# Staging the second graph's adjacency matrix in the idle head stack, with its own load semaphore

A Trainium2 kernel in raw Bass, reviewed for correctness before it was run.

## The reference

~~~python
import numpy as np
import jax
import jax.numpy as jnp
def _softmax(x, axis=-1):
    return jax.nn.softmax(x, axis=axis)
def _gelu(x):
    return jax.nn.gelu(x, approximate=True)
def _silu(x):
    return jax.nn.silu(x)
def _sigmoid(x):
    return jax.nn.sigmoid(x)
def _layernorm(x, axis=-1, eps=1e-05):
    m = jnp.mean(x, axis=axis, keepdims=True)
    v = jnp.var(x, axis=axis, keepdims=True)
    return (x - m) / jnp.sqrt(v + eps)
def _scatter_add(tgt, idx, src, axis=0):
    return tgt.at[idx].add(src)
def _segment_sum(src, seg, n):
    return jax.ops.segment_sum(src, seg, n)
kernel_name = 'mk_adj_seq_d2_adj_r2_1f9991'
def setup_inputs(seed: int=0):
    np.random.seed(seed)
    _w = jnp.asarray
    def _rec_inputs():
        import jax
        import jax.numpy as jnp
        _gk = jax.random.key(seed)
        x = 7.22e-05 + 1 * jax.random.normal(jax.random.fold_in(_gk, 1), (16, 512, 256), jnp.float32)
        _a = jax.random.bernoulli(jax.random.fold_in(_gk, 2), 0.0078125, (16, 512, 512))
        _a = jnp.logical_or(_a, jnp.swapaxes(_a, -1, -2))
        _a = jnp.logical_or(_a, jnp.eye(512, dtype=bool))
        adj = _a.astype(jnp.int32)
        return (x, adj)
    x, adj = _rec_inputs()
    def _L0_gnn_setup():
        import jax, jax.numpy as jnp
        import numpy as np
        B, N, E, FF, L = (8, 1024, 256, 128, 2)
        LN_EPS = 1e-05
        SCALE = float(np.sqrt(FF))
        def layer_norm(x, g, b):
            m = jnp.mean(x, axis=-1, keepdims=True)
            v = jnp.mean(jnp.square(x - m), axis=-1, keepdims=True)
            return (x - m) * jax.lax.rsqrt(v + LN_EPS) * g + b
        key = jax.random.key(seed)
        ks = jax.random.split(key, 9)
        s = 0.02
        node_fts = jax.random.normal(ks[0], (B, N, E), jnp.float32)
        rel_edges = jax.random.randint(ks[1], (B, N, N), 0, 2, jnp.int32)
        Wq = jax.random.normal(ks[2], (L, FF, E), jnp.float32) * s
        bq = jnp.zeros((L, FF), jnp.float32)
        Wk = jax.random.normal(ks[3], (L, FF, E), jnp.float32) * s
        bk = jnp.zeros((L, FF), jnp.float32)
        Wc = jax.random.normal(ks[4], (L, E, E), jnp.float32) * s
        ln_g = jnp.ones((L, E), jnp.float32)
        ln_b = jnp.zeros((L, E), jnp.float32)
        return {'node_fts': node_fts, 'rel_edges': rel_edges, 'Wq': Wq, 'bq': bq, 'Wk': Wk, 'bk': bk, 'Wc': Wc, 'ln_g': ln_g, 'ln_b': ln_b}
    _L0_gnn_all = _L0_gnn_setup()
    _L0_gnn_in = {k: v for k, v in _L0_gnn_all.items() if k in ('Wq', 'bq', 'Wk', 'bk', 'Wc', 'ln_g', 'ln_b')}
    del _L0_gnn_all
    def _L1_gnn_setup():
        import jax, jax.numpy as jnp
        import numpy as np
        B, N, D, H = (4, 1024, 256, 8)
        HD = D // H
        EPS = 1e-05
        key = jax.random.key(seed)
        ks = jax.random.split(key, 12)
        x = jax.random.normal(ks[0], (B, N, D), dtype=jnp.float32)
        adj = jax.random.randint(ks[1], (B, N, N), 0, 2, dtype=jnp.int32)
        adj = jnp.maximum(adj, jnp.eye(N, dtype=jnp.int32)[None, :, :])
        s = 1.0 / np.sqrt(D)
        Wq = jax.random.uniform(ks[2], (D, D), jnp.float32, -s, s)
        bq = jnp.zeros((D,), jnp.float32)
        Wk = jax.random.uniform(ks[3], (D, D), jnp.float32, -s, s)
        bk = jnp.zeros((D,), jnp.float32)
        Wv = jax.random.uniform(ks[4], (D, D), jnp.float32, -s, s)
        bv = jnp.zeros((D,), jnp.float32)
        Wo = jax.random.uniform(ks[5], (D, D), jnp.float32, -s, s)
        bo = jnp.zeros((D,), jnp.float32)
        gamma = jnp.ones((D,), jnp.float32)
        beta = jnp.zeros((D,), jnp.float32)
        return {'x': x, 'adj': adj, 'Wq': Wq, 'bq': bq, 'Wk': Wk, 'bk': bk, 'Wv': Wv, 'bv': bv, 'Wo': Wo, 'bo': bo, 'gamma': gamma, 'beta': beta}
    _L1_gnn_all = _L1_gnn_setup()
    _L1_gnn_in = {k: v for k, v in _L1_gnn_all.items() if k in ('Wq', 'bq', 'Wk', 'bk', 'Wv', 'bv', 'Wo', 'bo', 'gamma', 'beta')}
    del _L1_gnn_all
    return {'x': x, 'adj': adj, 'L0_gnn_Wq': _L0_gnn_in['Wq'], 'L0_gnn_bq': _L0_gnn_in['bq'], 'L0_gnn_Wk': _L0_gnn_in['Wk'], 'L0_gnn_bk': _L0_gnn_in['bk'], 'L0_gnn_Wc': _L0_gnn_in['Wc'], 'L0_gnn_ln_g': _L0_gnn_in['ln_g'], 'L0_gnn_ln_b': _L0_gnn_in['ln_b'], 'L1_gnn_Wq': _L1_gnn_in['Wq'], 'L1_gnn_bq': _L1_gnn_in['bq'], 'L1_gnn_Wk': _L1_gnn_in['Wk'], 'L1_gnn_bk': _L1_gnn_in['bk'], 'L1_gnn_Wv': _L1_gnn_in['Wv'], 'L1_gnn_bv': _L1_gnn_in['bv'], 'L1_gnn_Wo': _L1_gnn_in['Wo'], 'L1_gnn_bo': _L1_gnn_in['bo'], 'L1_gnn_gamma': _L1_gnn_in['gamma'], 'L1_gnn_beta': _L1_gnn_in['beta']}
def reference(x, adj, L0_gnn_Wq, L0_gnn_bq, L0_gnn_Wk, L0_gnn_bk, L0_gnn_Wc, L0_gnn_ln_g, L0_gnn_ln_b, L1_gnn_Wq, L1_gnn_bq, L1_gnn_Wk, L1_gnn_bk, L1_gnn_Wv, L1_gnn_bv, L1_gnn_Wo, L1_gnn_bo, L1_gnn_gamma, L1_gnn_beta):
    import jax
    import jax.numpy as jnp
    def _L0_gnn_ref(node_fts, rel_edges, Wq, bq, Wk, bk, Wc, ln_g, ln_b):
        import jax, jax.numpy as jnp
        import numpy as np
        B, N, E, FF, L = (8, 1024, 256, 128, 2)
        LN_EPS = 1e-05
        SCALE = float(np.sqrt(FF))
        def layer_norm(x, g, b):
            m = jnp.mean(x, axis=-1, keepdims=True)
            v = jnp.mean(jnp.square(x - m), axis=-1, keepdims=True)
            return (x - m) * jax.lax.rsqrt(v + LN_EPS) * g + b
        x = node_fts
        mask = rel_edges == 0
        for k in range(L):
            q = jnp.einsum('bnd,fd->bnf', x, Wq[k]) + bq[k]
            kk = jnp.einsum('bnd,fd->bnf', x, Wk[k]) + bk[k]
            scores = jnp.einsum('bof,bif->boi', q, kk) / SCALE
            scores = jnp.where(mask, -10000000000.0, scores)
            attn = jax.nn.softmax(scores, axis=2)
            attn = jnp.where(mask, 0.0, attn)
            ctx = jnp.einsum('boi,bid->bod', attn, x)
            ctx = jnp.einsum('bnd,ed->bne', ctx, Wc[k])
            x = layer_norm(x + ctx, ln_g[k], ln_b[k])
        return x
    def _L1_gnn_ref(x, adj, Wq, bq, Wk, bk, Wv, bv, Wo, bo, gamma, beta):
        import jax, jax.numpy as jnp
        import numpy as np
        B, N, D, H = (4, 1024, 256, 8)
        HD = D // H
        EPS = 1e-05
        b, n, d = x.shape
        scale = 1.0 / np.sqrt(HD).astype(np.float32)
        q = (x @ Wq + bq).reshape(b, n, H, HD)
        k = (x @ Wk + bk).reshape(b, n, H, HD)
        v = (x @ Wv + bv).reshape(b, n, H, HD)
        scores = jnp.einsum('bnhd,bmhd->bhnm', q, k) * scale
        mask = (adj == 0)[:, None, :, :]
        scores = jnp.where(mask, jnp.float32(-jnp.inf), scores)
        attn = jax.nn.softmax(scores, axis=-1)
        h = jnp.einsum('bhnm,bmhd->bnhd', attn, v).reshape(b, n, d)
        h = h @ Wo + bo
        y = h + x
        mu = jnp.mean(y, axis=-1, keepdims=True)
        var = jnp.mean(jnp.square(y - mu), axis=-1, keepdims=True)
        return (y - mu) * jax.lax.rsqrt(var + EPS) * gamma + beta
    x = _L0_gnn_ref(x, adj, L0_gnn_Wq, L0_gnn_bq, L0_gnn_Wk, L0_gnn_bk, L0_gnn_Wc, L0_gnn_ln_g, L0_gnn_ln_b)
    x = _L1_gnn_ref(x, adj, L1_gnn_Wq, L1_gnn_bq, L1_gnn_Wk, L1_gnn_bk, L1_gnn_Wv, L1_gnn_bv, L1_gnn_Wo, L1_gnn_bo, L1_gnn_gamma, L1_gnn_beta)
    return x
_drawn_inputs = setup_inputs
def setup_inputs(seed=0):
    import zlib
    import numpy as np
    out = dict(_drawn_inputs(seed))
    spreads = {'L0_gnn_bq': (0.0, 0.8),
     'L0_gnn_bk': (0.0, 0.8),
     'L0_gnn_ln_g': (1.0, 0.2),
     'L0_gnn_ln_b': (0.0, 0.1),
     'L1_gnn_bq': (0.0, 0.8),
     'L1_gnn_bk': (0.0, 0.8),
     'L1_gnn_bv': (0.0, 0.1),
     'L1_gnn_bo': (0.0, 0.1),
     'L1_gnn_gamma': (1.0, 0.2),
     'L1_gnn_beta': (0.0, 0.1)}
    factors = {'L0_gnn_Wq': 3.66, 'L0_gnn_Wk': 3.491}
    for name, (base, spread) in spreads.items():
        noise = np.random.default_rng([zlib.crc32(name.encode()), seed]).standard_normal(out[name].shape)
        drawn = base * np.exp(spread * noise) if base else spread * noise
        out[name] = jnp.asarray(drawn.astype(out[name].dtype))
    for name, factor in factors.items():
        out[name] = (out[name] * factor).astype(out[name].dtype)
    return out
~~~

## The kernel before

This version passed the check below.

Parts that the change does not touch are left out, as marked.

~~~python
from contextlib import ExitStack
import concourse.bass as bass
from concourse import mybir
P = 128
NB, N, D = 16, 512, 256
F = 128
H, HD = 8, 32
NT = N // P
DC = D // P
LN_EPS = 1e-5
L0_SCALE = float(F) ** -0.5 / 256
L1_SCALE = float(HD) ** -0.5 / 256
MASKED = -1e33
UP = 16.0
NONE_LEFT = 1e28
SUM_FLOOR = 0.5
LOOP_SLOTS = [("H", 3, "i"), ("H", 4, "i"), ("H", 5, "i"), ("L", 0, "i+2"), ("H", 6, "i"), ("H", 7, "i"),
              ("H", 0, "i+1"), ("H", 1, "i+1"), ("H", 2, "i+1"), ("L", 1, "i+2")]
LOOPS = NB - 2
LOOP_TILES = len(LOOP_SLOTS) * NT
TAIL_SLOTS = [("H", h, "i") for h in range(3, 8)] + [("H", h, "i+1") for h in range(8)]
AHEAD = 4
SBANKS = 3
LOOP_JOBS = [
# ... lines 25 to 43 left out
PRO_BLOCKS = [
# ... lines 45 to 54 left out
TAIL_JOBS = [
# ... lines 56 to 71 left out
PRO_TILES = NT * sum(len(slots) for _, slots, _, _ in PRO_BLOCKS)
PARTS = {"AV": 4, "OG": 3, "R": 1, "N": 1, "S": 1, "B": 1, "W": 1, "M": 1}
DVE_TILES, LAST_DVE_TILES = (3,), (1, 3)
def graph_attention(nc, x, adj, l0, l1, out):
    fp32, fp16, bf16, i32 = mybir.dt.float32, mybir.dt.float16, mybir.dt.bfloat16, mybir.dt.int32
    ALU, ACT = mybir.AluOpType, mybir.ActivationFunctionType
    x_v = x.rearrange("b (t p) d -> b p t d", p=P)
    adj_v = adj.rearrange("b (t p) k -> b p t k", p=P)
    out_v = out.rearrange("b (t p) d -> b p t d", p=P)
    ctx = ExitStack()
    with ctx:
        def sb(name, shape, dt=fp32):
            return ctx.enter_context(nc.sbuf_tensor(name, shape, dt))
        def sem(name):
            return ctx.enter_context(nc.semaphore(name))
# ... lines 87 to 108 left out
        x2 = sb("x2", [P, NT, D])
        adj_t = sb("adj_t", [P, NT // 2, N], i32)
        mask_a0 = sb("mask_a0", [P, NT, N], bf16)
        mask_a1 = sb("mask_a1", [P, NT, N], bf16)
        mask_h = sb("mask_h", [P, NT, N], bf16)
        xs = sb("xs", [P, 2, DC, NT, P], fp16)
        ys = sb("ys", [P, 2, DC, NT, P], fp16)
        xt = sb("xt", [P, 2, 2, DC, N], fp16)
        qt0 = sb("qt0", [P, 2, N], fp16)
        kt0 = sb("kt0", [P, 2, N], fp16)
        xw = sb("xw", [P, 2, NT, D], fp16)
        pt_l = sb("pt_l", [P, 2, NT, N], fp16)
        y_l = sb("y_l", [P, NT, D])
        xt2 = sb("xt2", [P, 2, DC, N], fp16)
        parts = sb("parts", [P, DC, 4, N], fp16)
        stack = sb("stack", [P, H, 2, N], fp16)
        v1 = sb("v1", [P, NT, D])
        pt_h = sb("pt_h", [P, 4, NT, N])
        rb = sb("rb", [P, N])
        ot = sb("ot", [P, 2, N])
        y_f = sb("y_f", [P, NT, D])
        masked_s = sb("masked_s", [P, 4, N])
        probs = sb("probs", [P, 4, N])
        nm_l = sb("nm_l", [P, 2, NT])
        nm_h = sb("nm_h", [P, H, NT])
        sum_l = sb("sum_l", [P, 2, NT])
        sum_h = sb("sum_h", [P, H, NT])
        some_l = sb("some_l", [P, NT])
        r_l = sb("r_l", [P, NT])
        r_h = sb("r_h", [P, 4, NT])
        r_wide = ot[:, 1].rearrange("p (t h d) -> p t h d", t=NT, h=4)
        stats = {s: sb(f"stats_{s}", [P, NT, 6]) for s in "LF"}
        moments = {s: sb(f"moments_{s}", [P, NT, 2]) for s in "LF"}
        minus_mean = {s: sb(f"minus_mean_{s}", [P, NT]) for s in "LF"}
        var_eps = {s: sb(f"var_eps_{s}", [P, NT]) for s in "LF"}
        rstd = {s: sb(f"rstd_{s}", [P, NT]) for s in "LF"}
        shift_wide = rb[:].rearrange("p (l c n) -> p l c n", l=2, c=DC)
        bo1 = ot[:, 1, 0:D]
        adj_spare = mask_h[:].rearrange("p t n -> p (t n)").bitcast(i32).rearrange("p (t n) -> p t n", t=2)
        raw_flat = pt_h[:].rearrange("p h t n -> p (h t n)")
        raw, at = {}, 0
        for name, width in (("wq0", 2 * DC * F), ("wk0", 2 * DC * F), ("wc0", 2 * DC * D),
                            ("wq1", DC * D), ("wk1", DC * D), ("wv1", DC * D)):
            raw[name] = raw_flat[:, at:at + width]
            at += width
        ps_s = [ctx.enter_context(nc.psum_tensor(f"ps_s{n}", [P, N], fp32)) for n in range(SBANKS)]
        ps_t = [ctx.enter_context(nc.psum_tensor(f"ps_t{n}", [P, NT, P], fp32)) for n in range(2)]
        ps_j = [ctx.enter_context(nc.psum_tensor(f"ps_j{n}", [P, N], fp32)) for n in range(3)]
        bounce = nc.dram_tensor("bounce", [DC, 4, HD, 4, N], fp16).ap()
        weights_in = sem("weights_in")
        ident_zero, ident_in, half_in = sem("ident_zero"), sem("ident_in"), sem("half_in")
        mean_in, bo_added, bx1_hi = sem("mean_in"), sem("bo_added"), sem("bx1_hi")
        pt_lo_ready, xw_hi = sem("pt_lo_ready"), sem("xw_hi")
        x_in, x1_in, adj_in = sem("x_in"), sem("x1_in"), sem("adj_in")
        mask0_ready, mask1_ready = sem("mask0_ready"), sem("mask1_ready")
        maskh_ready = [sem(f"maskh{r}_ready") for r in range(NT)]
        scores_done, masked, exps = sem("scores_done"), sem("masked"), sem("exps")
        transposed, copied_act, copied_dve = sem("transposed"), sem("copied_act"), sem("copied_dve")
        done = {j: sem(f"{j}_done") for j in
                ("QK", "AV", "XW", "Q", "K", "V", "O", "RB", "WO")}
        xs_hi, xs_ready, ys_hi, ys_ready = sem("xs_hi"), sem("xs_ready"), sem("ys_hi"), sem("ys_ready")
        xt_in, xt2_in = sem("xt_in"), sem("xt2_in")
        qk_hi, qk_ready, xw_ready, v_ready = sem("qk_hi"), sem("qk_ready"), sem("xw_ready"), sem("v_ready")
        weights0_in, weights1_in, wide_ready = sem("weights0_in"), sem("weights1_in"), sem("wide_ready")
        biases0_in, biases_in, bias0_ready = sem("biases0_in"), sem("biases_in"), sem("bias0_ready")
        bias_sums, bias_ready = sem("bias_sums"), sem("bias_ready")
        bias_added = sem("bias_added")
        scaled, weights_hi, weights_ready = sem("scaled"), sem("weights_hi"), sem("weights_ready")
        hi_ready = {j: sem(f"{j}_hi_ready") for j in "QK"}
        lo_ready = {j: sem(f"{j}_lo_ready") for j in "QK"}
        bounced = [sem(f"bounced{c}") for c in range(DC)]
        stacked = [sem(f"stacked{c}") for c in range(DC)]
        some_ready, r_l_ready = sem("some_ready"), sem("r_l_ready")
        r_h_ready, r_wide_ready = sem("r_h_ready"), sem("r_wide_ready")
        rb_ready, ot_ready = sem("rb_ready"), sem("ot_ready")
        y_ready = {s: sem(f"y_ready_{s}") for s in "LF"}
        stats_ready = {s: sem(f"stats_ready_{s}") for s in "LF"}
        aggregated = {s: sem(f"aggregated_{s}") for s in "LF"}
        moments_ready = {s: sem(f"moments_ready_{s}") for s in "LF"}
        rstd_ready = {s: sem(f"rstd_ready_{s}") for s in "LF"}
        normed = {s: sem(f"normed_{s}") for s in "LF"}
        gained = {s: sem(f"gained_{s}") for s in "LF"}
        ln_done = {s: sem(f"ln_done_{s}") for s in "LF"}
        xres_ready, out_stored = sem("xres_ready"), sem("out_stored")
        last_rows, last_stored = sem("last_rows"), sem("last_stored")
        waits_passed = sem("waits_passed")
        FIRST = 2
        N_WEIGHTS0_IN = 3
        N_WEIGHTS1_IN = 2 + 3 + 3
        N_BIASES0_IN = 2
        N_BIASES_IN = 3
        N_WEIGHTS_IN = 2 + 2 * 3
        def slots_before(i):
            return sum(len(slots) for _, slots, _, _ in PRO_BLOCKS) + len(LOOP_SLOTS) * i
        LAST_SLOTS = slots_before(LOOPS) + len(TAIL_SLOTS) - H
        def nth(b, l):
            if isinstance(b, int) and b + l == 1:
                return 2 if l else 1
            return 2 * b + l
        def l_buffer(b, l):
            return 1 if isinstance(b, int) and (b, l) == (1, 0) else l
        def q_and_k(b, l):
            if isinstance(b, int) and (b, l) == (1, 0):
                return xt2[:, 0], xt2[:, 1]
            return qt0[:], kt0[:]
        def by_dve(q, r):
            return r in (LAST_DVE_TILES if isinstance(q, int) and q >= LAST_SLOTS else DVE_TILES)
        def copied(q, r):
            mine = [t for t in range(NT) if by_dve(q, t) == by_dve(q, r)]
            before = q * (len(DVE_TILES) if by_dve(q, r) else NT - len(DVE_TILES))
            if isinstance(q, int) and q >= LAST_SLOTS:
                more = (q - LAST_SLOTS) * (len(LAST_DVE_TILES) - len(DVE_TILES))
                before += more if by_dve(q, r) else -more
            return copied_dve if by_dve(q, r) else copied_act, before + mine.index(r) + 1
        def scores_bank(pos):
            return pos % SBANKS if pos < LOOP_TILES - 1 else 1
        def scores_since(pos):
            return next(d for d in range(1, LOOP_TILES) if scores_bank((pos - d) % LOOP_TILES) == scores_bank(pos))
        def x_tile(b):
            return x2 if isinstance(b, int) and b == 1 else x0
        def x_loaded(b):
            if early(b, 2):
                return (x_in, 16) if b == 0 else (x1_in, 16)
            return x_in, 16 * b
        def early(count, n):
            return isinstance(count, int) and count < n
        def settle(eng):
            eng.sem_inc(waits_passed, 1)
        def program(walk, loop):
            q, last = 0, {}
            for n, (ahead, slots, pre, jobs) in enumerate(PRO_BLOCKS):
                after = ("H", 3, 0) if n == len(PRO_BLOCKS) - 1 else None
                b_ = block(q, slots, pre=pre, jobs=jobs, last=last, after=after, at=q * NT - PRO_TILES, ahead=ahead,
                           prev=PRO_BLOCKS[n - 1][1][-1] if n else None)
                walk(b_)
                q += len(slots)
                last = b_.in_bank
            from_prologue = last
            def named(rows, i):
                graph_of = {"i": i, "i+1": i + 1, "i+2": i + 2}
                return [tuple(graph_of.get(v, v) if isinstance(v, str) else v for v in row) for row in rows]
            def before_loop_body(i):
                return {bank: from_prologue.get(bank, ()) + occupants
                        for bank, occupants in block(0, (), jobs=named(LOOP_JOBS, i - 1)).in_bank.items()}
            with loop(0, LOOPS) as i:
                walk(block(slots_before(i), named(LOOP_SLOTS, i), jobs=named(LOOP_JOBS, i),
                           last=before_loop_body(i), before=True, after=("H", 3, i + 1), prev=("L", 1, i + 1)))
            i = LOOPS
            walk(block(slots_before(i), named(TAIL_SLOTS, i), jobs=named(TAIL_JOBS, i),
                       last=before_loop_body(i), before=True, prev=("L", 1, i + 1)))
        class block:
            def __init__(self, q0, slots, pre=(), jobs=(), last=(), before=False, after=None, at=0, ahead=AHEAD, prev=None):
                self.q0, self.slots, self.before, self.after, self.at = q0, slots, before, after, at
                self.n, self.ahead, self.prev = len(slots) * NT, ahead, prev
                self.in_bank = dict(last)
                self.pre, self.jobs = [], {}
                for name, banks, b, l in pre:
                    self.pre += [(name, banks, b, l, half, self.occupy(name, banks, b, l, half))
                                 for half in range(PARTS.get(name, 2))]
                ordered = sorted((k, n, half) for n, row in enumerate(jobs) for half, k in enumerate(row[4]))
                for k, n, half in ordered:
                    name, banks, b, l, _ = jobs[n]
# ... lines 271 to 282 left out
                return before
            def tile(self, k):
                s, r = k // NT, k % NT
                if s < 0:
                    return None if self.prev is None else (self.q0 + s, r, *self.prev, None)
                pos = (self.at + k) % LOOP_TILES
                if s < len(self.slots):
                    return (self.q0 + s, r, *self.slots[s], pos)
                return None if self.after is None else (self.q0 + s, r, *self.after, pos)
            def tiles_at(self, k, ahead):
                first = not self.before and k == 0
                ks = range(0 if first else k + ahead, k + ahead + 1)
                return [t for t in map(self.tile, ks) if t is not None]
            def slot_of(self, kind, n, b):
                for s, (kind_, n_, b_) in enumerate(self.slots):
                    same_graph = b is b_ or (isinstance(b, int) and isinstance(b_, int) and b == b_)
                    if (kind_, n_) == (kind, n) and same_graph:
                        return self.q0 + s
                return self.q0 - 1
            def late_jobs(self, k):
                got = list(self.jobs.get(k - 1, ()))
                return got + (list(self.jobs.get(k, ())) if k >= self.n - 1 else [])
        PART_PAIRS = ((0, 0), (0, 1), (1, 0))
        split_weights = [
            [(raw["wq0"][:, l * DC * F:(l + 1) * DC * F], lambda a, l=l: wq0[:, a, l].rearrange("p c f -> p (c f)")),
             (raw["wk0"][:, l * DC * F:(l + 1) * DC * F], lambda a, l=l: wk0[:, a, l].rearrange("p c f -> p (c f)")),
             (raw["wc0"][:, l * DC * D:(l + 1) * DC * D], lambda a, l=l: wc0[:, a, l].rearrange("p c f -> p (c f)"))]
            for l in range(2)]
        split_weights += [[
            (raw["wq1"], lambda a: wq1[:, a].rearrange("p c f -> p (c f)")),
            (raw["wk1"], lambda a: wk1[:, a].rearrange("p c f -> p (c f)")),
            (raw["wv1"], lambda a: wv1[:, a].rearrange("p c f -> p (c f)")),
        ]]
        blk = ctx.enter_context(nc.Block())
        @blk.sync
        def _(sp):
            def load_adj(b, h):
                if not early(b, 1):
                    sp.wait_ge(mask0_ready, 2 * b + h)
                    settle(sp)
                dst = adj_spare if early(b, 1) and h == 1 else adj_t[:]
                sp.dma_start(dst, adj_v[b][:, 2 * h:2 * h + 2]).then_inc(adj_in, 16)
            def load_raw(name, src, done_in):
                sp.dma_start(raw[name].rearrange("p (c e) -> p c e", c=DC),
                             src.rearrange("(c p) e -> p c e", p=P)).then_inc(done_in, 16)
            def load_layer(l, done_in):
                for name, src, width in (("wq0", l0["Wq"], F), ("wk0", l0["Wk"], F), ("wc0", l0["Wc"], D)):
                    sp.dma_start(raw[name][:, l * DC * width:(l + 1) * DC * width].rearrange("p (c f) -> p c f", c=DC),
                                 src[l].rearrange("(c p) f -> p c f", p=P)).then_inc(done_in, 16)
            def load_x(b):
                if not early(b, 2):
                    sp.wait_ge(y_ready["L"], 2 * nth(0 if early(b, 3) else b - 1, 0) + 2)
                    settle(sp)
                sp.dma_start(x_tile(b)[:], x_v[b]).then_inc(x_loaded(b)[0], 16)
            def turn_x(b, l):
                L = nth(b, l)
                if l == 0:
                    sp.wait_ge(xs_ready, b + 1)
                else:
                    sp.wait_ge(ys_ready, nth(b, 0) + 1)
                settle(sp)
                if early(b, 2) and l == 1:
                    sp.wait_ge(done["XW"], 2 * L)
                    settle(sp)
                elif not early(b, 2):
                    sp.wait_ge(done["XW"], 2 * (L - 1))
                    settle(sp)
                if not early(L, 1):
                    sp.wait_ge(xt_in, 16 * L)
                    settle(sp)
                sp.dma_start_transpose(xt[:, l_buffer(b, l)].rearrange("p a c (t n) -> p (a c t) n", n=P),
                                       (ys if l else xs)[:].rearrange("p a c t k -> p (a c t k)"))\
                    .then_inc(xt_in, 16)
            def turn_x2(b):
                sp.wait_ge(ys_ready, nth(b, 1) + 1)
                settle(sp)
                if not early(b, 1):
                    sp.wait_ge(done["V"], 2 * b)
                    settle(sp)
# ... lines 362 to 365 left out
            def copy_mask1(b):
                if not early(b, 1):
                    for r in range(NT):
                        sp.wait_ge(maskh_ready[r], 16 * b)
                        settle(sp)
                sp.wait_ge(mask0_ready, 2 * (b + 1))
                settle(sp)
                sp.dma_start(mask_a1[:], mask_a0[:]).then_inc(mask1_ready, 16)
            def copy_maskh(b, tiles, each, rows=range(NT)):
                for r in rows:
# ... lines 376 to 380 left out
            def stack_parts(c, b, tiles):
# ... lines 382 to 388 left out
                settle(sp)
                if not early(tiles, 1):
                    sp.wait_ge(scores_done, tiles)
                    settle(sp)
                for s in range(4):
                    qa, ka = s // 2, 2 + s % 2
                    for dst, a in ((0, qa), (1, ka)):
                        sp.dma_start(stack[HD * s:HD * s + HD, 4 * c:4 * c + 4, dst, :],
                                     bounce[c, :, :, a, :].rearrange("g d n -> d g n")).then_inc(stacked[c], 16)
            load_x(0)
            load_layer(0, weights0_in)
            for dst, src in ((bq0, l0["bq"]), (bk0, l0["bk"])):
                sp.dma_start(dst[:], src).then_inc(biases0_in, 16)
            load_adj(0, 0)
            load_adj(0, 1)
            load_x(1)
            turn_x(0, 0)
            for dst, src in ((gain_c[:].rearrange("p l c -> p (l c)"), l0["g_c"]),
                             (shift_c[:].rearrange("p l c -> p (l c)"), l0["b_c"])):
                sp.dma_start(dst, src).then_inc(weights1_in, 16)
            load_layer(1, weights1_in)
            for name, src in (("wq1", l1["Wq"]), ("wk1", l1["Wk"]), ("wv1", l1["Wv"])):
                load_raw(name, src, weights1_in)
            turn_x(1, 0)
            for dst, src in ((bq1, l1["bq"]), (bk1, l1["bk"])):
                sp.dma_start(dst[:], src).then_inc(biases_in, 16)
            sp.dma_start(bv1[:], l1["bv"].partition_broadcast(P)).then_inc(biases_in, 16)
            copy_mask1(0)
# ... lines 417 to 465 left out
        def _(pool):
# ... lines 467 to 469 left out
            pool.wait_ge(ident_zero, 1)
            pool.affine_select(out=ident[:], in_=ident[:], compare_op=ALU.is_equal, fill=0.0, base=0,
                               pattern=[[-1, P]], channel_multiplier=1).then_inc(ident_in, 1)
            def rstd_of(s, c):
                pool.wait_ge(moments_ready[s], c + 1)
                pool.tensor_tensor(rstd[s][:], var_eps[s][:], minus_half[:], ALU.pow).then_inc(rstd_ready[s], 1)
            def gain_and_shift(s, c, y, norm, dst):
# ... lines 477 to 480 left out
                pool.tensor_tensor(dst[:], dst[:], h, ALU.add).then_inc(ln_done[s], 1)
            def split(src, dst, high, ready, n):
                src = src[:].rearrange("p t (c k) -> p c t k", c=DC)
                pool.tensor_copy(dst[:, 0], src).then_inc(high, 1)
                pool.wait_ge(high, n + 1)
                pool.tensor_tensor(dst[:, 1], src, dst[:, 0], ALU.subtract).then_inc(ready, 1)
            def split_x(b):
                pool.wait_ge(*x_loaded(b))
                settle(pool)
                if not early(b, 1):
                    pool.wait_ge(xt_in, 16 * (nth(b - 1, 0) + 1))
                    settle(pool)
                split(x_tile(b), xs, xs_hi, xs_ready, b)
            def split_y(b, l):
                rstd_of("L", nth(b, l))
                pool.wait_ge(normed["L"], nth(b, l) + 1)
                settle(pool)
                if l == 0 and early(b, 2):
                    if b == 1:
                        pool.wait_ge(xt_in, 16 * (nth(0, 1) + 1))
                        settle(pool)
                elif l == 1 and early(b, 1):
                    pool.wait_ge(xt_in, 16 * (nth(1, 1) + 1))
                    settle(pool)
# ... lines 505 to 514 left out
            def residual(b):
                pool.wait_ge(ln_done["L"], 2 * NB if isinstance(b, int) and b == NB - 1 else 2 * b + 3)
                settle(pool)
                pool.tensor_copy(y_f[:], x2[:]).then_inc(xres_ready, 1)
# ... lines 519 to 563 left out
        def _(pe):
# ... lines 565 to 583 left out
            def scores(q, r, kind, n, b, pos):
                n_tile = NT * q + r
                dst = ps_s[scores_bank(pos)][:]
                since = scores_since(pos)
                if not early(n_tile, since):
                    pe.wait_ge(masked, n_tile - since + 1)
                if kind == "L":
# ... lines 591 to 597 left out
                else:
                    if r == 0 and n % 4 == 0:
                        pe.wait_ge(stacked[n // 4], 16 * 8 * (b + 1))
                    pe.matmul(dst, stack[:, n, 0, r * P:(r + 1) * P], stack[:, n, 1, :],
                              start=True, stop=True).then_inc(scores_done, 1)
            def split_product(dst, lhs, rhs, chunks=DC, more=False):
                terms = [(a, c, e) for e in range(chunks) for a, c in PART_PAIRS]
                for n, (a, c, e) in enumerate(terms):
                    last = pe.matmul(dst, lhs(a, e), rhs(c, e), start=n == 0,
                                     stop=n == len(terms) - 1 and not more)
                return last
            def transposes(q, r, kind, n, b, pos, before_last):
                pe.wait_ge(exps, NT * q + r + 1)
                if before_last is not None and before_last[2] == "L":
                    r_, l, b_ = before_last[1], before_last[3], before_last[4]
                    pe.wait_ge(pt_lo_ready, NT * nth(b_, l) + r_ + 1)
                if not early(NT * q + r, 2):
                    pe.wait_ge(*(copied(q, r - 2) if r >= 2 else copied(q - 1, r + 2)))
                for t in range(NT):
                    last = pe.transpose(ps_t[r % 2][:, t], probs[:, r, t * P:(t + 1) * P], ident[:])
                last.then_inc(transposed, 1)
            def job(name, banks, b, l, half, before, blk_):
                L = nth(b, l)
# ... lines 621 to 640 left out
                if name == "QK":
                    pe.wait_ge(xt_in, 16 * (L + 1))
                    if early(b, 2) and half == 0:
                        pe.wait_ge(weights_ready, l + 1)
                    out_bank = bank(banks[half], before)
# ... lines 646 to 669 left out
                if name == "QH":
                    pe.wait_ge(xt2_in, 16 * (b + 1))
                    if early(b, 1) and half == 0:
                        pe.wait_ge(weights_in, 16 * N_WEIGHTS_IN)
                        pe.wait_ge(weights_ready, 3)
# ... lines 675 to 718 left out
            def walk(b_):
                for j in b_.pre:
                    job(*j, b_)
                for k in range(b_.n):
                    ahead = b_.tiles_at(k, b_.ahead)
                    if k == 0 and not b_.before:
                        for t in ahead:
                            scores(*t)
                        ahead = []
                    transposes(*b_.tile(k), b_.tile(k - 2))
# ... lines 729 to 737 left out
        def _(act):
            def exp(q, r, kind, n, b, pos):
                tile = NT * q + r
                act.wait_ge(masked, tile + 1)
                if not early(tile, 4):
                    act.wait_ge(transposed, tile - 3)
                nm, total = (nm_l, sum_l) if kind == "L" else (nm_h, sum_h)
# ... lines 745 to 751 left out
            def job(name, banks, b, l, half, before, blk_):
                L = nth(b, l)
# ... lines 754 to 781 left out
                if name == "QH":
                    act.wait_ge(done["QK"[half]], DC * b + l + 1)
                    if not early(b, 1):
                        act.wait_ge(bounced[l], 16 * b)
                    bias = (bq1, bk1)[half]
                    act.activation(parts[:, l, 2 * half], bank, ACT.Identity, bias=bias[:, l:l + 1])\
                        .then_inc(hi_ready["QK"[half]], 1)
                if name == "OG" and half == 2:
                    g = l
                    act.wait_ge(done["RB"], FIRST + 2 * b + g + 1)
# ... lines 792 to 802 left out
            def copy_now(b_, k):
                t = b_.tile(k)
                if not by_dve(*t[:2]):
                    copy_tile(*t)
            act.sem_inc(rb_ready, FIRST)
            program(walk, act.Fori)
        @blk.vector
        def _(dve):
            def mask(q, r, kind, n, b, pos):
                tile = NT * q + r
                dve.wait_ge(scores_done, tile + 1)
                if not early(tile, 4):
                    dve.wait_ge(exps, tile - 3)
                if kind == "L":
                    if r == 0:
                        dve.wait_ge(*((mask1_ready, 16 * (b + 1)) if n else (mask0_ready, 2 * (b + 1))))
                    m, nm, n, scale = (mask_a0, mask_a1)[n], nm_l, l_buffer(b, n), L0_SCALE
                else:
                    if n == 0:
# ... lines 822 to 824 left out
                dve.tensor_tensor_reduce(out=masked_s[:, r], in0=ps_s[scores_bank(pos)][:], in1=m[:, r], scale=-scale,
                                         scalar=NONE_LEFT, op0=ALU.add, op1=ALU.min,
                                         accum_out=nm[:, n, r:r + 1]).then_inc(masked, 1)
            def copy_tile(q, r, kind, n, b, pos):
                dve.wait_ge(transposed, NT * q + r + 1)
                dst = (pt_l[:, 0] if kind == "L" else pt_h[:, n % 4])[:, :, r * P:(r + 1) * P]
                dve.tensor_copy(dst, ps_t[r % 2][:]).then_inc(copied_dve, 1)
            def low_tile(q, r, kind, n, b, pos):
                dve.wait_ge(transposed, NT * q + r + 1)
                dve.wait_ge(*copied(q, r))
                at = slice(r * P, (r + 1) * P)
                low_part(pt_l[:, 1, :, at], ps_t[r % 2][:], pt_l[:, 0, :, at], pt_lo_ready)
            def statistics(s, c, y, half):
                dve.wait_ge(y_ready[s], (FIRST if s == "F" else 0) + 2 * c + half + 1)
                for t in range(2 * half, 2 * half + 2):
                    last = dve.bn_stats(stats[s][:, t], y[:, t])
                last.then_inc(stats_ready[s], 1)
                if half == 1:
                    dve.wait_ge(stats_ready[s], 2 * c + 2)
                    settle(dve)
                    for t in range(NT):
                        last = dve.bn_aggr(moments[s][:, t], stats[s][:, t])
                    last.then_inc(aggregated[s], 1)
                    dve.wait_ge(aggregated[s], c + 1)
                    dve.tensor_scalar(minus_mean[s][:], moments[s][:, :, 0], -1.0, None, ALU.mult)
                    dve.tensor_scalar(var_eps[s][:], moments[s][:, :, 1], LN_EPS, None, ALU.add)\
                        .then_inc(moments_ready[s], 1)
            def low_part(dst, full, high, ready):
                dve.tensor_tensor(dst, full, high, ALU.subtract).then_inc(ready, 1)
            def low_weights(n):
                for m, (full, part) in enumerate(split_weights[n]):
                    dve.wait_ge(weights_hi, n * len(split_weights[n]) + m + 1)
                    last = dve.scalar_tensor_tensor(part(1), full, UP, part(0), ALU.mult, ALU.subtract)
                last.then_inc(weights_ready, 1)
            def make_mask(b, h):
                if h == 0 and not early(b, 1):
                    dve.wait_ge(mask1_ready, 16 * b)
                dve.wait_ge(adj_in, 32 if early(b, 1) else 16 * (2 * b + h + 1))
                settle(dve)
                src = adj_spare if early(b, 1) and h == 1 else adj_t[:]
                dve.tensor_scalar(mask_a0[:, 2 * h:2 * h + 2], src, 0.0, MASKED, ALU.is_equal,
                                  ALU.mult).then_inc(mask0_ready, 1)
            def job(name, banks, b, l, half, before, blk_):
                L = nth(b, l)
                if name == "S":
                    dve.wait_ge(biases0_in, 16 * N_BIASES0_IN)
                    dve.tensor_scalar(bq0[:, 0:1], bq0[:, 0:1], UP, None, ALU.mult)
                    dve.tensor_scalar(bk0[:, 0:1], bk0[:, 0:1], UP, None, ALU.mult).then_inc(bias0_ready, 1)
                    low_weights(0)
                    make_mask(0, 0)
                    make_mask(0, 1)
                    dve.wait_ge(weights1_in, 16 * N_WEIGHTS1_IN)
                    dve.tensor_copy(shift_wide, shift_c[:].unsqueeze(3).to_broadcast([P, 2, DC, P]))\
                        .then_inc(wide_ready, 1)
                if name == "B":
                    dve.wait_ge(biases_in, 16 * N_BIASES_IN)
                    dve.wait_ge(bias_sums, 1)
                    wide, sums = (ps_j[bank][:] for bank in banks)
                    dve.tensor_tensor(bq0[:, 1:2], bq0[:, 1:2], sums[:, 0:1], ALU.add)
                    dve.tensor_tensor(bk0[:, 1:2], bk0[:, 1:2], sums[:, 1:2], ALU.add)
                    dve.tensor_tensor(bq1[:], bq1[:], sums[:, 2:4], ALU.add)
                    dve.tensor_tensor(bk1[:], bk1[:], sums[:, 4:6], ALU.add).then_inc(bias_added, 1)
                    dve.wait_ge(bias_added, 1)
                    for bias in (bq0[:, 1:2], bk0[:, 1:2], bq1[:], bk1[:]):
                        dve.tensor_scalar(bias, bias, UP, None, ALU.mult)
                    dve.tensor_scalar(bx1[:], wide[:, 0:D], UP, None, ALU.mult).then_inc(bx1_hi, 1)
                    dve.wait_ge(bx1_hi, 1)
                    lower = slice(P // 2, P)
                    dve.scalar_tensor_tensor(bx1[lower], wide[lower, 0:D], UP, bx1[lower], ALU.mult, ALU.subtract)
                    dve.tensor_tensor(bv1[:], bv1[:], wide[:, D:2 * D], ALU.add).then_inc(bias_ready, 1)
                if name == "W":
                    names = ((("wq0", F), ("wk0", F), ("wc0", D)), (("wq1", D), ("wk1", D), ("wv1", D)))[l - 1]
                    first = DC if l == 1 else 0
                    for c in range(DC):
                        for raw_n, width in names:
                            w = raw[raw_n][:, (first + c) * width:(first + c + 1) * width]
                            last = dve.tensor_scalar(w, w, gain_c[:, l - 1, c:c + 1], None, ALU.mult)
                    last.then_inc(scaled, 1)
# ... lines 903 to 914 left out
                if name == "R":
                    g = l
                    G = 2 * b + g
# ... lines 918 to 929 left out
                if name == "XW":
                    dve.wait_ge(xw_hi, 2 * L + half + 1)
                    dve.scalar_tensor_tensor(xw[:, 1, nts], two, 1 / UP, xw[:, 0, nts], ALU.mult,
                                             ALU.subtract).then_inc(xw_ready, 1)
                if name == "AV" and half % 2 == 1:
                    if half == 1:
                        dve.wait_ge(done["AV"], NT * L + 2)
# ... lines 937 to 940 left out
                        dve.wait_ge(r_l_ready, L + 1)
                        if not early(L, 1):
                            dve.wait_ge(gained["L"], L)
                        if l == 0:
# ... lines 945 to 947 left out
                    dve.wait_ge(done["AV"], NT * L + half + 1)
                    src = x1 if l else x_tile(b)
                    for t in range(2):
                        nt = half - 1 + t
                        last = dve.scalar_tensor_tensor(y_l[:, nt], ps_j[banks[half // 2]][:, t * D:(t + 1) * D],
                                                        r_l[:, nt:nt + 1], src[:, nt], ALU.mult, ALU.add)
                    last.then_inc(y_ready["L"], 1)
                    statistics("L", L, y_l, half // 2)
# ... lines 956 to 962 left out
                if name == "V":
                    dve.wait_ge(done["V"], 2 * b + half + 1)
                    dve.scalar_tensor_tensor(v1[:, nts], two, 1 / UP, bv1[:].unsqueeze(1).to_broadcast([P, 2, D]),
                                             ALU.mult, ALU.add)\
                        .then_inc(v_ready, 1)
                if name == "OG" and half == 2:
                    g = l
                    dve.wait_ge(done["O"], 2 * (2 * b + g + 1))
# ... lines 971 to 977 left out
            def walk(b_):
                for j in b_.pre:
                    job(*j, b_)
                for k in range(b_.n):
                    for t in b_.tiles_at(k, b_.ahead - 1):
                        mask(*t)
                    t = b_.tile(k)
# ... lines 985 to 1003 left out
def kernel(**inputs):
# ... lines 1005 to 1010 left out
    def dram(name, a):
        a = _np.ascontiguousarray(a)
        arrays[name] = a
        return nc.dram_tensor(name, a.shape, _mybir.dt.from_np(a.dtype), kind="ExternalInput").ap()
# ... lines 1015 to 1041 left out
    out = nc.dram_tensor("out_dram", arrays["x_dram"].shape, _mybir.dt.float32, kind="ExternalOutput").ap()
# ... lines 1043 to 1046 left out
~~~

## The change

The adjacency of graph 1 used to pass through `adj_t` half by half, so its second half could only be fetched after the first half's mask was built. `stack` is unused until graph 0 reaches its attention heads, so an int32 view of its first half, `adj_next`, now receives both halves of graph 1's adjacency with no wait. These two loads count on a new semaphore, `adj1_in`. Graphs from 2 on keep the single `adj_t` buffer, with their `adj_in` thresholds lowered by the two loads that moved.

~~~diff
--- before.py
+++ after.py
@@ -144,8 +144,10 @@
         rstd = {s: sb(f"rstd_{s}", [P, NT]) for s in "LF"}
         shift_wide = rb[:].rearrange("p (l c n) -> p l c n", l=2, c=DC)
         bo1 = ot[:, 1, 0:D]
         adj_spare = mask_h[:].rearrange("p t n -> p (t n)").bitcast(i32).rearrange("p (t n) -> p t n", t=2)
+        adj_next = stack[:].rearrange("p h a n -> p (h a n)").bitcast(i32)[:, 0:NT * N] \
+            .rearrange("p (t n) -> p t n", t=NT)
         raw_flat = pt_h[:].rearrange("p h t n -> p (h t n)")
         raw, at = {}, 0
         for name, width in (("wq0", 2 * DC * F), ("wk0", 2 * DC * F), ("wc0", 2 * DC * D),
                             ("wq1", DC * D), ("wk1", DC * D), ("wv1", DC * D)):
@@ -158,9 +160,9 @@
         weights_in = sem("weights_in")
         ident_zero, ident_in, half_in = sem("ident_zero"), sem("ident_in"), sem("half_in")
         mean_in, bo_added, bx1_hi = sem("mean_in"), sem("bo_added"), sem("bx1_hi")
         pt_lo_ready, xw_hi = sem("pt_lo_ready"), sem("xw_hi")
-        x_in, x1_in, adj_in = sem("x_in"), sem("x1_in"), sem("adj_in")
+        x_in, x1_in, adj_in, adj1_in = sem("x_in"), sem("x1_in"), sem("adj_in"), sem("adj1_in")
         mask0_ready, mask1_ready = sem("mask0_ready"), sem("mask1_ready")
         maskh_ready = [sem(f"maskh{r}_ready") for r in range(NT)]
         scores_done, masked, exps = sem("scores_done"), sem("masked"), sem("exps")
         transposed, copied_act, copied_dve = sem("transposed"), sem("copied_act"), sem("copied_dve")
@@ -229,8 +231,16 @@
         def x_loaded(b):
             if early(b, 2):
                 return (x_in, 16) if b == 0 else (x1_in, 16)
             return x_in, 16 * b
+        def adj_tile(b, h):
+            if early(b, 2):
+                return (adj_t[:], adj_spare)[h] if b == 0 else adj_next[:, 2 * h:2 * h + 2]
+            return adj_t[:]
+        def adj_loaded(b, h):
+            if early(b, 2):
+                return (adj_in, 32) if b == 0 else (adj1_in, 32)
+            return adj_in, 16 * (2 * b + h - 1)
         def early(count, n):
             return isinstance(count, int) and count < n
         def settle(eng):
             eng.sem_inc(waits_passed, 1)
@@ -316,13 +326,12 @@
         blk = ctx.enter_context(nc.Block())
         @blk.sync
         def _(sp):
             def load_adj(b, h):
-                if not early(b, 1):
+                if not early(b, 2):
                     sp.wait_ge(mask0_ready, 2 * b + h)
                     settle(sp)
-                dst = adj_spare if early(b, 1) and h == 1 else adj_t[:]
-                sp.dma_start(dst, adj_v[b][:, 2 * h:2 * h + 2]).then_inc(adj_in, 16)
+                sp.dma_start(adj_tile(b, h), adj_v[b][:, 2 * h:2 * h + 2]).then_inc(adj_loaded(b, h)[0], 16)
             def load_raw(name, src, done_in):
                 sp.dma_start(raw[name].rearrange("p (c e) -> p c e", c=DC),
                              src.rearrange("(c p) e -> p c e", p=P)).then_inc(done_in, 16)
             def load_layer(l, done_in):
@@ -858,12 +867,11 @@
                 last.then_inc(weights_ready, 1)
             def make_mask(b, h):
                 if h == 0 and not early(b, 1):
                     dve.wait_ge(mask1_ready, 16 * b)
-                dve.wait_ge(adj_in, 32 if early(b, 1) else 16 * (2 * b + h + 1))
+                dve.wait_ge(*adj_loaded(b, h))
                 settle(dve)
-                src = adj_spare if early(b, 1) and h == 1 else adj_t[:]
-                dve.tensor_scalar(mask_a0[:, 2 * h:2 * h + 2], src, 0.0, MASKED, ALU.is_equal,
+                dve.tensor_scalar(mask_a0[:, 2 * h:2 * h + 2], adj_tile(b, h), 0.0, MASKED, ALU.is_equal,
                                   ALU.mult).then_inc(mask0_ready, 1)
             def job(name, banks, b, l, half, before, blk_):
                 L = nth(b, l)
                 if name == "S":
~~~

## The check

The check is the build for the chip, then a run in the instruction-level simulator with its race detector on. The run must end, and the outputs must be finite and agree with the reference within bounds. The ways it can end:

A. it passes
B. a data race: two accesses to the same memory (SBUF, PSUM or DRAM) that nothing orders, a PSUM bank conflict among them
C. a semaphore race: a wait that different increments can meet, or an increment or clear that is not ordered with a wait and can change what the wait sees
D. deadlock or hang: instructions wait on each other for ever, whether the build finds the cycle, the simulator stops, or the run times out
E. NaN or inf turns up in an output or on the way
F. wrong values: finite, but they differ from the reference by more than the check allows
G. a read of memory that was never written or still holds another tile's data, or an access out of bounds
H. the build refuses the kernel: no space, an operand or instruction that the hardware rules do not allow, or a check of the builder such as low-precision accumulation
I. the chip stops the program with an error

## The review, before the run

**`stack` used again after the staging: least trust.** `adj_next` covers `NT * N` = 2048 int32, which is 4096 fp16 per partition. A row of `stack` holds 8·2·512 = 8192 fp16, so the view is exactly heads 0 to 3. `stack_parts(0, …)` writes these bytes for graph 0. Its visible score wait is skipped when `early(tiles, 1)`, and no new wait on the mask was added.

The order must therefore come through other semaphores.
- `nth` gives (0,0)=0, (1,0)=1, (0,1)=2, (1,1)=3, so L(1,0) runs before L(0,1).
- On VectorE, the first mask tile of L(1,0) waits for `mask0_ready` at 4. Both `make_mask(1, h)` calls must stand before it in the same queue, or the kernel would already have hung.
- The masks of L(0,1), its AV results and `moments_ready["L"]` come later in that queue.
- `split_y(0, 1)` needs those moments, and `turn_x2(0)` waits `ys_ready` at `nth(b, 1) + 1` = 3 on the sync queue itself. `QH` waits `xt2_in`, then come the parts, the bounce and the stack DMAs.

Every read of `adj_next` thus precedes the overwrite. The two incoming DMAs precede it too, because VectorE saw `adj1_in` at 32 before reading. The existing code already relies on a later VectorE increment covering earlier VectorE instructions, for example in the `last.then_inc` loops.

**First write to `stack`.** No visible code touches it earlier. The visible aliases are on `ot`, `rb`, `mask_h` and `pt_h`. A use in the omitted lines is possible but has no sign here.

**Semaphore counts.**
- `adj_in`: graph 0 gives 32. For b ≥ 2 the threshold is 16·(2b+h−1). Graph 2 waits for 48 and 64; graph 15 half 1 waits for 480. Loads on it are 2 + 2·14 = 30, which is 480.
- `adj1_in`: two loads give 32, and both halves wait for 32, the full total, so a partial DMA completion cannot satisfy the wait.
- `mask0_ready`: still one increment per half. Graph 2 half 0 waits for 4 and half 1 for 5. Each `adj_in` load from graph 2 on starts only after the earlier ones were observed, so no threshold can be met by a different load.

**`adj_t` and `adj_spare`.** Graph 0 half 0 in `adj_t` is read before `mask0_ready` reaches 1, and the next writer waits for 4. `adj_spare` lies in `mask_h`. `copy_mask1(0)` on the sync queue still waits `mask0_ready` at 2 before any later copy into `mask_h`. The removed waits at 2 and 3 are not visibly needed by another transfer: `turn_x`, `load_x` and `copy_mask1` carry their own.

**Deadlock.** `make_mask(1, 0)` now needs both loads of graph 1. That could close a cycle only if the omitted sync code between the two calls waited for work that VectorE does between the two masks. The old second load itself waited for the first mask, so the calls probably stand close together. The loads now issue with fewer waits than before.

**Trips.** The loop's L0 slots are for `i+2`, so a symbolic b starts at 2. `early(b, 2)` is false for it, and every trip gets the general formula. Load and mask share `adj_tile` and `adj_loaded`, so buffer and semaphore cannot disagree. The subtraction on a symbolic value has precedents such as `2 * (L - 1)`.

**Shapes and dtypes.** The bitcast yields 4096 int32 and the slice 2048, viewed as [P, 4, 512]. Each half is [P, 2, 512], matching both the DRAM slice and the mask output. Offsets are multiples of 4 bytes. The same kind of bitcast already serves `adj_spare`.

**Space.** No SBUF or PSUM is added. One semaphore brings the visible list to about 91; the core has 256, of which some are reserved.

**Numerics.** The mask operation and its inputs are unchanged. The `stack` bytes are fully rewritten across 4·32 partitions before TensorE reads them.

Chances: A 87%, B 5%, C 2%, D 3%, E 0.5%, F 1%, G 0.5%, H 1%, I 0%.

Forecast: A.

## The result

The version failed with a data race.

~~~text
RaceCondition: Single-core race (core 0)
WRITE(mask_a0) without proper synchronization with prior op READ(mask_a0) which is DVE instruction #20, but this WRITE is only synchronized with DVE instructions through #18.
Prior Instruction I-4217 : DVE TENSOR_TENSOR_REDUCE_ADD_MIN out=[dt.float32@masked_s_set+1536:[[2048, 128], [1, 512]], dt.float32@nm_l_set+3:[[8, 128], [1, 1]]] in=[dt.float32@ps_s0_set:[[512, 128], [1, 512]], dt.bfloat16@mask_a0_set+1536:[[2048, 128], [1, 512]], 10000000000000000000000000000, -0.00034526698300124393] isa_opcode=174 verify=True op_name=TENSOR_TENSOR_REDUCE_ADD_MIN rd1_en=True subdim=0 shape=CustomDveShape.TTSS imm2=0.0 row=1 perf_max=0 stateful=False 
Current Instruction I-4231 : DVE TensorScalarPtr out=[dt.bfloat16@mask_a0_set+1024:[[2048, 128], [1, 1024]]] in=[dt.int32@stack_set+1024:[[4096, 128], [1, 1024]], 0, -1000000000000000000000000000000000] op0=AluOpType.is_equal reverse0=False op1=AluOpType.mult reverse1=False apply_transpose=False is_tensor_scalar_addr=False is_scalar_tensor_tensor=False is_tensor_tensor_scan=False negate_second_output=False  update:S[mask0_ready]++1
~~~

## The repair

A later version passed the same check. Against the failing version:

~~~diff
--- before.py
+++ after.py
@@ -862,18 +862,20 @@
                 dve.tensor_tensor(dst, full, high, ALU.subtract).then_inc(ready, 1)
             def low_weights(n):
                 for m, (full, part) in enumerate(split_weights[n]):
                     dve.wait_ge(weights_hi, n * len(split_weights[n]) + m + 1)
                     last = dve.scalar_tensor_tensor(part(1), full, UP, part(0), ALU.mult, ALU.subtract)
                 last.then_inc(weights_ready, 1)
             def make_mask(b, h):
                 if h == 0 and not early(b, 1):
                     dve.wait_ge(mask1_ready, 16 * b)
+                if early(b, 2) and b == 1:
+                    dve.wait_ge(masked, NT)
                 dve.wait_ge(*adj_loaded(b, h))
                 settle(dve)
                 dve.tensor_scalar(mask_a0[:, 2 * h:2 * h + 2], adj_tile(b, h), 0.0, MASKED, ALU.is_equal,
                                   ALU.mult).then_inc(mask0_ready, 1)
             def job(name, banks, b, l, half, before, blk_):
                 L = nth(b, l)
                 if name == "S":
                     dve.wait_ge(biases0_in, 16 * N_BIASES0_IN)
                     dve.tensor_scalar(bq0[:, 0:1], bq0[:, 0:1], UP, None, ALU.mult)
~~~

## Why

The fault is on `mask_a0`, a buffer that the paragraph on the change does not name; in the diff it stands only as the destination of the rewritten `make_mask` line.

**The two accesses.** The prior instruction writes `masked_s_set+1536` and `nm_l_set+3` and reads `mask_a0_set+1536`, so it is `mask` with r = 3 in `nm_l` row 0. `mask_a0` serves layer 0, and `l_buffer` gives graph 1 row 1 there. Graphs from 2 on use row 0 too, but their masks need a `mask0_ready` count that includes `make_mask(1, 1)`, so this is graph 0, tile 3 of L(0,0). The current instruction reads `stack_set+1024`, which is `adj_next[:, 2:4]`, and writes 1024 elements from `mask_a0_set+1024`. That is `make_mask(1, 1)`. It overwrites elements 1024 to 2047; the read covers 1536 to 2047. This is a write after a read, both on VectorE.

**What ordered them before.** The old `load_adj(1, 1)` waited with `sp.wait_ge(mask0_ready, 2 * b + h)`, that is 3. The third increment is made by `make_mask(1, 0)`. The load then raised `adj_in`, and `make_mask(1, 1)` waited for 64. The chain ran from `make_mask(1, 0)` through the sync queue and the DMA back to VectorE. An increment of a later VectorE compute instruction covers earlier ones, so the chain also covered tile 3's read. The wait appeared to protect `adj_t`, and it protected `mask_a0` as well.

**What the change removed.** `if not early(b, 2):` drops that wait for graph 1, and `adj1_in` is raised by two loads that wait for no mask of graph 1. At 32 it says that the loads have landed, and not that tile 3's mask is done. By the message, all of VectorE's waits up to this point reach only its instruction #18, while the read is #20.

The call sites of `make_mask(1, h)` lie in left-out lines, but one position follows. The change leaves the call sites alone, and the dropped waits stood for 2 and 3. The wait for 2 reaches only `make_mask(0, 1)`. So in the version that passed, the edge covering #20 came through `make_mask(1, 0)`, which must stand after tile 3's mask and before `make_mask(1, 1)`.

**The loop.** From graph 2 on, `load_adj(b, 1)` still waits for `2 * b + 1`, which keeps the chain. Only graph 1 lost it.

**The repair.** `dve.wait_ge(masked, NT)` is the cure. Each `mask` adds one to `masked`, so 4 means that the first four masks are complete. The prologue's slot order is left out above. The fit of this value, and the passing run, agree with L(0,0) being the first slot. VectorE then waits for the completion of the very reads whose rows it overwrites, so this is an order between the accesses and not only a way to satisfy the check. It cannot hang: the increment comes from an instruction earlier in the same queue. The line `if early(b, 2) and b == 1:` only limits the wait to the graph that lost its edge. `stack`, `adj_next`, `adj1_in` and the lowered `adj_in` thresholds stay as they were, and the later version passes with them, so the check finds no fault in them once the order on `mask_a0` is restored.

**Not settled.** The message does not say which wait reaches #18. Nor does it say whether tile 2's read, which the write also overlaps, was uncovered. The wait also stands before `make_mask(1, 0)`; a repair for h = 1 alone is not run.

## On a chip

Harm on a chip is not shown. The Trainium skill's page "VectorE: DVE Perf Modes" measures stale data for a read after a write on the same engine with no semaphore and finds that one instruction between removes it, but it measures no write after a read. By the argument above `make_mask(1, 0)` lies between these two, so real corruption looks unlikely, though no run on a chip supports that.

## The review in hindsight

The review chose A. The step that went wrong is: "The removed waits at 2 and 3 are not visibly needed by another transfer". It asked whether another DMA needed the waits, but never whether a VectorE instruction did. It also never listed `mask_a0`, the destination of the very instruction whose wait was rewritten, among the buffers to check.

The visible code was enough to raise the suspicion. `make_mask` writes `mask_a0[:, 2 * h:2 * h + 2]`, and `mask` reads it through `in1=m[:, r]`. For graph 1 the visible waits in `make_mask` were then `mask1_ready` at 16, which follows only graph 0's masks being built, and `adj1_in`, whose two loads no longer wait for any mask in `load_adj`. Neither visibly covers the reads of L(0,0). The first visible VectorE wait on `exps` that would cover tile 3 is the one before tile 7, at `tile - 3` = 4.

The review even stated the tool that finds it: "a later VectorE increment covering earlier VectorE instructions". Applied to the old wait for 3, it shows that this wait had carried the order. The kernel's waits on VectorE's own semaphores, such as `dve.wait_ge(bx1_hi, 1)`, show that queue order alone was not relied on for those reads after writes. The exact gap at #18 did need the left-out call sites. The analysis of `stack` and the semaphore counts held: the later version passes with them unchanged.

## What to carry to other kernels

When a change removes a wait, for example because a buffer now has a place of its own, list every pair of accesses that the wait ordered, including pairs on other buffers and within one engine that were ordered only through the round trip over another queue. For each instruction whose wait is rewritten, check the readers of its destination as well as the writers of its source. Here the check reported a write after a read on one engine as a race although both stood in one queue, and a wait on the readers' own completion count supplied the order.
